# A change to a kernel

A Trainium2 kernel in Tile for eight cores. Each change is traced through the code before it is run; then its result is given, and at the end why.

## The inputs

From the reference program:

~~~python
kernel_name = 'mk_sandwich_d2_jaxref_r4_d745db'
~~~

The reference program's inputs, by name, type and shape, before any split over the cores:

~~~text
L0_attn_x: bfloat16 [4, 1024, 256]
L0_attn_wq: bfloat16 [256, 256]
L0_attn_bq: bfloat16 [256]
L0_attn_wk: bfloat16 [256, 256]
L0_attn_bk: bfloat16 [256]
L0_attn_wv: bfloat16 [256, 256]
L0_attn_bv: bfloat16 [256]
L0_attn_wo: bfloat16 [256, 256]
L0_attn_bo: bfloat16 [256]
L0_ffn_sg_w: bfloat16 [512, 256]
L0_ffn_su_w: bfloat16 [512, 256]
L0_ffn_sd_w: bfloat16 [256, 512]
L0_ffn_router_w: bfloat16 [8, 256]
L0_ffn_routing_bias: bfloat16 [8]
L0_ffn_wg: bfloat16 [8, 512, 256]
L0_ffn_wu: bfloat16 [8, 512, 256]
L0_ffn_wd: bfloat16 [8, 256, 512]
L1_attn_Wq: bfloat16 [256, 256]
L1_attn_bq: bfloat16 [256]
L1_attn_Wk: bfloat16 [256, 64]
L1_attn_bk: bfloat16 [64]
L1_attn_Wv: bfloat16 [256, 64]
L1_attn_bv: bfloat16 [64]
L1_attn_Wo: bfloat16 [256, 256]
L1_attn_bo: bfloat16 [256]
L1_ffn_gate_w: bfloat16 [8, 256]
L1_ffn_W1: bfloat16 [8, 384, 256]
L1_ffn_W2: bfloat16 [8, 256, 192]
L1_ffn_Ws1: bfloat16 [768, 256]
L1_ffn_Ws2: bfloat16 [256, 384]
~~~

## The kernel

This version passes the check below.

~~~python
import concourse.bass as bass
import concourse.tile as tile
from concourse import mybir
from concourse.masks import make_identity
BF = mybir.dt.bfloat16
F32 = mybir.dt.float32
FR = mybir.dt.float32r
ALU = mybir.AluOpType
ACT = mybir.ActivationFunctionType
AX = mybir.AxisListType
RG = [list(range(8))]
SHIFT = 160.0
DEN_LO = 1e-30
DEN_HI = 1e30
def input_shard_spec():
    r8 = ("core_a", "core_b", "hbm")
    r4 = ("core_a", "core_b")
    return {
        "L0_attn_x": (None, r8, None),
        "L0_ffn_wg": (r8, None, None),
        "L0_ffn_wu": (r8, None, None),
        "L0_ffn_wd": (r8, None, None),
        "L0_ffn_sg_w": (r4, "hbm"),
        "L0_ffn_su_w": (r4, "hbm"),
        "L0_ffn_sd_w": ("hbm", r4),
        "L1_ffn_W1": (r8, None, None),
        "L1_ffn_W2": (r8, None, None),
    }
def kernel(tc, ins, outs):
    nc = tc.nc
    out = outs[0]
    with tc.sbuf_pool(name="cst", bufs=1) as cst, tc.sbuf_pool(name="wk", bufs=2) as wk, tc.sbuf_pool(
        name="wk3", bufs=3
    ) as wk3, tc.sbuf_pool(name="wk8", bufs=7) as wk8, tc.psum_pool(name="psc", bufs=2) as psc, tc.psum_pool(name="pgen", bufs=2) as pgen, tc.psum_pool(
        name="pacc", bufs=1
    ) as pacc, tc.psum_pool(name="pav", bufs=1) as pav:
        def ct(shape, dt, name):
            return cst.tile(shape, dt, name=name)
        with tc.manual_schedule():
            emit(tc, nc, ins, out, cst, wk, wk3, wk8, psc, pgen, pacc, pav)
def emit(tc, nc, ins, out, cst, wk, wk3, wk8, psc, pgen, pacc, pav):
    def ct(shape, dt, name):
        return cst.tile(shape, dt, name=name)
    kp = "(k p) n -> p k n"
    DMA = nc.sync.dma_start
    x0 = ct([128, 4, 256], BF, "x0")
    wkv = ct([128, 2, 512], BF, "wkv")
    bkvr = ct([1, 512], BF, "bkvr")
    bqr = ct([1, 256], BF, "bqr")
    bor = ct([1, 256], BF, "bor")
    wq0 = ct([128, 2, 256], BF, "wq0")
    wo0 = ct([128, 2, 256], BF, "wo0")
    sgu = ct([128, 3, 128], BF, "sgu")
    wg = ct([128, 4, 256], BF, "wg")
    wu = ct([128, 4, 256], BF, "wu")
    wd = ct([128, 2, 512], BF, "wd")
    row = "(o n) -> o n"
    DMA2 = nc.scalar.dma_start
    DMA(out=x0[:, 0, :], in_=ins["L0_attn_x"][0, :, :])
    DMA2(out=x0[:, 1, :], in_=ins["L0_attn_x"][1, :, :])
    DMA(out=x0[:, 2, :], in_=ins["L0_attn_x"][2, :, :])
    DMA2(out=x0[:, 3, :], in_=ins["L0_attn_x"][3, :, :])
    DMA2(out=wkv[:, :, 0:256], in_=ins["L0_attn_wk"][:, :].rearrange(kp, p=128))
    DMA(out=wkv[:, :, 256:512], in_=ins["L0_attn_wv"][:, :].rearrange(kp, p=128))
    DMA(out=bkvr[:, 0:256], in_=ins["L0_attn_bk"][:].rearrange(row, o=1))
    DMA(out=bkvr[:, 256:512], in_=ins["L0_attn_bv"][:].rearrange(row, o=1))
    DMA(out=wg[:], in_=ins["L0_ffn_wg"][0, :, :].rearrange(kp, p=128))
    DMA(out=wu[:], in_=ins["L0_ffn_wu"][0, :, :].rearrange(kp, p=128))
    DMA(out=wd[:], in_=ins["L0_ffn_wd"][0, :, :].rearrange(kp, p=128))
    DMA(out=sgu[:, 0, :], in_=ins["L0_ffn_sg_w"][:, :])
    DMA(out=sgu[:, 1, :], in_=ins["L0_ffn_su_w"][:, :])
    DMA(out=sgu[:, 2, :], in_=ins["L0_ffn_sd_w"][:, :])
    DMA(out=wq0[:], in_=ins["L0_attn_wq"][:, :].rearrange(kp, p=128))
    DMA(out=bqr[:], in_=ins["L0_attn_bq"][:].rearrange(row, o=1))
    DMA(out=wo0[:], in_=ins["L0_attn_wo"][:, :].rearrange(kp, p=128))
    DMA(out=bor[:], in_=ins["L0_attn_bo"][:].rearrange(row, o=1))
    rw = ct([8, 256], BF, "rw")
    rb = ct([128, 8], BF, "rb")
    gw = ct([8, 256], BF, "gw")
    DMA(out=rw[:], in_=ins["L0_ffn_router_w"][:, :])
    DMA(out=rb[:], in_=ins["L0_ffn_routing_bias"][:].partition_broadcast(128))
    DMA(out=gw[:], in_=ins["L1_ffn_gate_w"][:, :])
    wq1r = ct([128, 2, 256], BF, "wq1r")
    wk1r = ct([128, 2, 64], BF, "wk1r")
    wv1 = ct([128, 2, 64], BF, "wv1")
    wo1 = ct([128, 2, 256], BF, "wo1")
    bo1 = ct([128, 256], BF, "bo1")
    bv1 = ct([128, 64], BF, "bv1")
    brq = ct([4, 4, 32], BF, "brq")
    brk = ct([1, 4, 32], BF, "brk")
    def loads1():
        DMA(out=wq1r[:], in_=ins["L1_attn_Wq"][:, :].rearrange(kp, p=128))
        DMA(out=wk1r[:], in_=ins["L1_attn_Wk"][:, :].rearrange(kp, p=128))
        DMA(out=wv1[:], in_=ins["L1_attn_Wv"][:, :].rearrange(kp, p=128))
        DMA(out=brq[:, :, 0:16], in_=ins["L1_attn_bq"][:].rearrange("(h g d) -> g h d", h=4, g=4))
        DMA(out=brk[0:1, :, 0:16], in_=ins["L1_attn_bk"][:].rearrange("(o h d) -> o h d", o=1, h=4))
        DMA(out=wo1[:], in_=ins["L1_attn_Wo"][:, :].rearrange(kp, p=128))
        DMA(out=bo1[:], in_=ins["L1_attn_bo"][:].partition_broadcast(128))
        DMA(out=bv1[:], in_=ins["L1_attn_bv"][:].partition_broadcast(128))
    nhalf = ct([128, 1], F32, "nhalf")
    nc.gpsimd.memset(nhalf[:], -0.5)
    ident = ct([128, 128], BF, "ident")
    make_identity(nc, ident[:])
    ones = ct([1, 512], BF, "ones")
    nc.vector.memset(ones[:], 1.0)
    identf = ct([128, 128], F32, "identf")
    nc.vector.tensor_copy(identf[:], ident[:])
    onef = ct([128, 1], F32, "onef")
    nc.vector.memset(onef[:], 1.0)
    mask = ct([128, 8], F32, "mask")
    with nc.allow_low_precision("0/1 mask"):
        nc.vector.reduce_sum(mask[:], ident[:].rearrange("p (h e) -> p h e", e=16), axis=AX.X)
    nc.vector.memset(brq[:], 0.0)
    nc.vector.memset(brk[:], 0.0)
    nc.vector.memset(brq[:, :, 16:17], -SHIFT)
    nc.vector.memset(brk[:, :, 16:17], 1.0)
    loads1()
    wo0f = ct([128, 2, 256], FR, "wo0f")
    wq1 = ct([128, 2, 4, 4, 32], BF, "wq1")
    wk1 = ct([128, 2, 4, 32], BF, "wk1")
    def gen(dt=F32, n=512):
        return pgen.tile([128, n], dt, name="gen")
    def sct():
        return psc.tile([128, 2, 512], F32, name="sc")
    def hop(n):
        for _ in range(n):
            yield
    def transp(dst, src, np_=128):
        nc.tensor.transpose(dst, src, ident[0:np_, 0:np_])
    def copy(act, o, s):
        if act:
            nc.scalar.copy(o, s)
        else:
            nc.vector.tensor_copy(o, s)
    def stats(src):
        st = wk8.tile([128, 6], F32, name="st")
        mv = wk8.tile([128, 2], F32, name="mv")
        ve = wk8.tile([128, 1], F32, name="ve")
        rs = wk8.tile([128, 1], F32, name="rs")
        nc.vector.bn_stats(st[:], src)
        nc.vector.bn_aggr(mv[:], st[:])
        nc.gpsimd.tensor_scalar(ve[:], mv[:, 1:2], 1e-5, 1.0, ALU.add, ALU.mult)
        nc.gpsimd.tensor_tensor(rs[:], ve[:], nhalf[:], ALU.pow)
        return mv, rs
    def ln_tile(dst, src, mv, rs):
        nc.vector.tensor_scalar(dst, src, mv[:, 0:1], rs[:], ALU.subtract, ALU.mult)
    def drain(g):
        for _ in g:
            pass
    def seq(*gs):
        for g in gs:
            yield from g
    def par(main, *sides, finish=True):
        acc = [0.0] * len(sides)
        live = [True] * len(sides)
        for _ in main:
            for k, (g, rate) in enumerate(sides):
                acc[k] += rate
                while live[k] and acc[k] >= 1:
                    acc[k] -= 1
                    live[k] = next(g, "end") != "end"
            yield
        gs = [g for k, (g, _) in enumerate(sides) if live[k] and (finish is True or k < finish)]
        while gs:
            gs = [g for g in gs if next(g, "end") != "end"]
            yield
    warm = gen()
    for k in range(30):
        nc.tensor.matmul(warm[:, 0:128], ident[:], ident[:], start=True, stop=True)
    xT0 = ct([128, 2, 512], BF, "xT0")
    kvc = ct([128, 4, 2, 17], F32, "kvc")
    qT0 = ct([128, 2, 512], FR, "qT0")
    ln0 = [stats(x0[:, b, :]) for b in range(4)]
    def l0_in(b):
        xn = wk3.tile([128, 256], BF, name="xn")
        ln_tile(xn[:], x0[:, b, :], *ln0[b])
        tp = gen(BF, 1024)
        for kk in range(2):
            transp(tp[:, kk * 128 : kk * 128 + 128], xn[:, kk * 128 : kk * 128 + 128])
        copy(
            b % 2,
            xT0[:, :, b * 128 : b * 128 + 128],
            tp[:, 0:256].rearrange("p (k t) -> p k t", k=2),
        )
    def l0_kv(p):
        ps = sct()
        for i in range(2):
            b = 2 * p + i
            for kk in range(2):
                nc.tensor.matmul(
                    ps[:, i, :], xT0[:, kk, b * 128 : b * 128 + 128], wkv[:, kk, :], start=kk == 0, stop=False
                )
            nc.tensor.matmul(ps[:, i, :], ones[:, 0:128], bkvr[:], start=False, stop=True)
        kf = wk.tile([128, 2, 256], BF, name="ct")
        vf = wk.tile([128, 2, 2, 129], BF, name="kve")
        mn = wk.tile([128, 2, 256], F32, name="wb")
        ex = wk.tile([128, 2, 256], F32, name="wb1")
        nc.gpsimd.memset(vf[:, :, :, 128:129], 1.0)
        nc.scalar.activation(mn[:], ps[:, :, 0:256], ACT.Relu, scale=-1.0)
        nc.scalar.activation(ex[:], mn[:], ACT.Exp, scale=-1.0)
        nc.scalar.copy(vf[:, :, :, 0:128], ps[:, :, 256:512].rearrange("p b (j n) -> p b j n", j=2))
        nc.vector.scalar_tensor_tensor(kf[:], ps[:, :, 0:256], 0.0, ex[:], ALU.max, ALU.add)
        return kf, vf
    def l0_state(b, kf, vf):
        ps = gen()
        for j in range(2):
            nc.tensor.matmul(
                ps[:, j * 129 : j * 129 + 129],
                kf[:, b % 2, j * 128 : j * 128 + 128],
                vf[:, b % 2, j, :],
                start=j == 0,
                stop=True,
                skip_group_check=True,
            )
        tm = wk.tile([128, 2, 8, 16], F32, name="tm")
        p3 = ps[:, 0:258].rearrange("p (j n) -> p j n", j=2)
        nc.vector.tensor_tensor(
            tm[:],
            p3[:, :, 0:128].rearrange("p j (h e) -> p j h e", e=16),
            mask[:].unsqueeze(1).unsqueeze(3).to_broadcast([128, 2, 8, 16]),
            ALU.mult,
        )
        nc.vector.reduce_sum(kvc[:, b, :, 0:16], tm[:].rearrange("p j h e -> p j e h"), axis=AX.X)
        nc.vector.tensor_copy(kvc[:, b, :, 16], p3[:, :, 128])
    mym = [ct([128, n], BF, "mym%d" % i) for i, n in enumerate((1152, 768, 1536))]
    evm = [ct([128, 8, n], BF, "evm%d" % i) for i, n in enumerate((1152, 768, 1536))]
    mysh, evsh = mym[0][:, 0:384], evm[0][:, :, 0:384]
    myw = [mym[0][:, 384:1152], mym[1][:], mym[2][:, 0:768], mym[2][:, 768:1536]]
    evw = [evm[0][:, :, 384:1152], evm[1][:], evm[2][:, :, 0:768], evm[2][:, :, 768:1536]]
    myl = ct([128, 1280], BF, "myl")
    def w0_share():
        ps = pacc.tile([128, 1024], BF, name="acc")
        for k, a in enumerate((0, 2, 1)):
            transp(ps[:, k * 128 : k * 128 + 128], sgu[:, a, :])
        nc.scalar.copy(mysh[:, 0:256], ps[:, 0:256])
        nc.scalar.mul(mysh[:, 256:384], ps[:, 256:384], 0.5)
    def w0_expert(i):
        ps = (pav if i % 2 == 0 else pacc).tile([128, 1024], BF, name="av" if i % 2 == 0 else "acc")
        for kk in range(2):
            ks = slice(kk * 128, kk * 128 + 128)
            transp(ps[:, kk * 128 : kk * 128 + 128], wg[:, i, ks])
            transp(ps[:, 256 + kk * 128 : 384 + kk * 128], wu[:, i, ks])
            transp(ps[:, 512 + kk * 128 : 640 + kk * 128], wd[:, kk, i * 128 : i * 128 + 128])
        copy(i % 2 == 0, myw[i], ps[:, 0:768])
    def l0_q(j):
        ps = gen()
        js = slice(j * 128, j * 128 + 128)
        for kk in range(2):
            nc.tensor.matmul(ps[:], wq0[:, kk, js], xT0[:, kk, :], start=kk == 0, stop=False)
        nc.tensor.matmul(ps[:], bqr[:, js], ones[:], start=False, stop=True)
        mq = wk.tile([128, 512], F32, name="wb")
        eq = wk.tile([128, 512], F32, name="wb1")
        nc.scalar.activation(mq[:], ps[:], ACT.Relu, scale=-1.0)
        nc.scalar.activation(eq[:], mq[:], ACT.Exp, scale=-1.0)
        nc.vector.scalar_tensor_tensor(qT0[:, j, :], ps[:], 0.0, eq[:], ALU.max, ALU.add)
    l0_in(0)
    l0_in(1)
    l0_in(2)
    l0_in(3)
    kv0 = l0_kv(0)
    kv1 = l0_kv(1)
    w0_expert(0)
    w0_share()
    l0_state(0, *kv0)
    l0_state(1, *kv0)
    w0_expert(1)
    l0_state(2, *kv1)
    l0_state(3, *kv1)
    w0_expert(2)
    w0_expert(3)
    kva = ct([128, 8, 136], F32, "evl")
    dsts = [kva] + evm
    srcs = [kvc[:].rearrange("p b j e -> p (b j e)")] + [m[:] for m in mym]
    with tc.collective(replica_groups=RG, shared_outs=[e[:] for e in dsts], sems=4) as cc:
        incs = [
            cc.remote_dma_broadcast_einops(d[:], m, remote_sem=cc.sems[k], repeat="R p f -> S p R f")
            for k, (d, m) in enumerate(zip(dsts, srcs))
        ]
        for k, d in enumerate(dsts):
            cc.wait_inc(cc.sems[k], incs[k], acquire=[d[:]])
    def gather(dst, src):
        with tc.collective(replica_groups=RG, shared_outs=[dst[:]], sems=1) as cc:
            (rsem,) = cc.sems
            inc = cc.remote_dma_broadcast_einops(dst[:], src[:], remote_sem=rsem, repeat="R p f -> S p R f")
            cc.wait_inc(rsem, inc, acquire=[dst[:]])
    l0_q(0)
    l0_q(1)
    rwT = ct([128, 2, 8], F32, "rwT")
    gwT = ct([128, 2, 8], F32, "gwT")
    ps = gen(BF, 1024)
    for kk in range(2):
        ks = slice(kk * 128, kk * 128 + 128)
        transp(ps[:, kk * 8 : kk * 8 + 8], rw[:, ks], 8)
        transp(ps[:, 16 + kk * 8 : 24 + kk * 8], gw[:, ks], 8)
    nc.scalar.copy(rwT[:].rearrange("p k e -> p (k e)"), ps[:, 0:16])
    nc.scalar.copy(gwT[:].rearrange("p k e -> p (k e)"), ps[:, 16:32])
    nc.scalar.copy(wo0f[:], wo0[:])
    xr = ct([128, 4, 256], F32, "xr")
    xT = ct([128, 2, 512], BF, "xT")
    def chain(b, src, xin, rT, lg_of, act, lag):
        mv1, rs1 = stats(src)
        yield from hop(lag)
        t = wk.tile([128, 256], F32, name="ct")
        nmr = wk8.tile([128, 1], F32, name="nmr")
        nc.vector.scalar_tensor_tensor(t[:], src, rs1[:], xin, ALU.mult, ALU.add)
        nc.vector.scalar_tensor_tensor(nmr[:], mv1[:, 0:1], -1.0, rs1[:], ALU.mult, ALU.mult)
        mv2, rs2 = stats(t[:])
        nc.gpsimd.tensor_scalar(xr[:, b, :], t[:], 1.0, nmr[:], ALU.mult, ALU.add)
        yield from hop(lag)
        bt = slice(b * 128, b * 128 + 128)
        if rT is None:
            xf = wk.tile([128, 256], BF, name="xfb")
            ln_tile(xf[:], t[:], mv2, rs2)
            yield from hop(lag)
            ps = gen(BF, 1024)
            for kk in range(2):
                transp(ps[:, kk * 128 : kk * 128 + 128], xf[:, kk * 128 : kk * 128 + 128])
            copy(act, xT[:, :, bt], ps[:, 0:256].rearrange("p (k t) -> p k t", k=2))
            yield from hop(lag)
            return
        xf = wk.tile([128, 256], F32, name="xf")
        ln_tile(xf[:], t[:], mv2, rs2)
        yield from hop(lag)
        ps = gen()
        for kk in range(2):
            nc.tensor.transpose(ps[:, kk * 128 : kk * 128 + 128], xf[:, kk * 128 : kk * 128 + 128], identf[:])
        xTf = wk.tile([128, 2, 128], F32, name="tm")
        nc.vector.tensor_copy(xTf[:], ps[:, 0:256].rearrange("p (k t) -> p k t", k=2))
        if act:
            nc.scalar.copy(xT[:, :, bt], ps[:, 0:256].rearrange("p (k t) -> p k t", k=2))
        else:
            nc.gpsimd.tensor_copy(xT[:, :, bt], xTf[:])
        yield from hop(lag)
        ps = gen()
        for kk in range(2):
            nc.tensor.matmul(ps[:, 0:8], xTf[:, kk, :], rT[:, kk, :], start=kk == 0, stop=kk == 1)
        yield from lg_of(b, ps[:, 0:8])
    xw, wbs = {}, {}
    wts0 = [ct([128, 8], BF, "wts%d" % b) for b in range(4)]
    def bcast_w(dst, lhs, act):
        n = len(lhs)
        for q in range(0, n, 4):
            m = min(4, n - q)
            ps = gen()
            for k in range(m):
                nc.tensor.matmul(
                    ps[:, k * 128 : k * 128 + 128], lhs[q + k], ident[:], start=k == 0, stop=True, skip_group_check=True
                )
            copy(act, dst[:, q : q + m, :].rearrange("p e t -> p (e t)"), ps[:, 0 : m * 128])
            yield
    def small(n, dt=F32):
        return wk8.tile([128, 8], dt, name=n)
    def route0(act, lag=1):
        def f(b, lp):
            lg, th, pr, pm, m8 = small("lg"), small("th8"), small("pr"), small("pm"), small("m8")
            sm = wk8.tile([128, 1], F32, name="sm")
            wts = wts0[b]
            nc.vector.tensor_tensor(lg[:], lp, rb[:], ALU.add)
            nc.scalar.activation(th[:], lg[:], ACT.Tanh, scale=0.5)
            nc.vector.max(m8[:], lg[:])
            yield from hop(lag)
            nc.vector.tensor_scalar(pr[:], th[:], 1.0, None, ALU.add)
            nc.vector.scalar_tensor_tensor(pm[:], lg[:], m8[:, 1:2], pr[:], ALU.is_ge, ALU.mult)
            nc.vector.reduce_sum(sm[:], pm[:], axis=AX.X)
            nc.vector.reciprocal(sm[:], sm[:])
            nc.vector.tensor_scalar(wts[:], pm[:], sm[:], 0.5, ALU.mult, ALU.mult)
            yield
        return f
    def scale_x(b, act):
        wb = wk.tile([128, 8, 128], BF, name="wb")
        yield from bcast_w(wb, [wts0[b][:, e : e + 1].to_broadcast([128, 128]) for e in range(8)], act)
        xw[b] = wk.tile([128, 8, 2, 128], BF, name="xw")
        for e in range(8):
            nc.gpsimd.tensor_tensor(
                xw[b][:, e, :, :],
                xT[:, :, b * 128 : b * 128 + 128],
                wb[:, e : e + 1, :].to_broadcast([128, 2, 128]),
                ALU.mult,
            )
            if e % 2:
                yield
    def route1(act, lag):
        def f(b, lp):
            lg, pr, pm, m8, nm = small("lg"), small("pr"), small("pm"), small("m8"), small("th8")
            sm = wk8.tile([128, 1], F32, name="sm")
            wts = small("wts", BF)
            nc.vector.tensor_copy(lg[:], lp)
            nc.vector.max(m8[:], lg[:])
            nc.vector.tensor_scalar(nm[:], lg[:], m8[:, 0:1], None, ALU.subtract)
            nc.scalar.activation(pr[:], nm[:], ACT.Exp)
            yield from hop(lag)
            nc.vector.reduce_sum(sm[:], pr[:], axis=AX.X)
            nc.vector.scalar_tensor_tensor(pm[:], lg[:], m8[:, 1:2], pr[:], ALU.is_ge, ALU.mult)
            nc.vector.reciprocal(sm[:], sm[:])
            nc.vector.tensor_scalar(wts[:], pm[:], sm[:], 0.5, ALU.mult, ALU.mult)
            wr = wk.tile([128, 8, 64], BF, name="wr")
            nc.gpsimd.tensor_copy(wr[:], wts[:].unsqueeze(2).to_broadcast([128, 8, 64]))
            yield from hop(lag)
            lhs = []
            for p in range(4):
                for k in range(2):
                    lhs.append(wts[:, 2 * p + k : 2 * p + k + 1].to_broadcast([128, 128]))
                lhs.append(wr[:, 2 * p : 2 * p + 2, :].rearrange("p a c -> p (a c)"))
            wbs[b] = wk.tile([128, 12, 128], BF, name="xw" if b >= 2 else "wb1")
            yield from bcast_w(wbs[b], lhs, act)
        return f
    def ffn(units, silu, tiles, acc):
        n = len(units)
        hs = {}
        def gu(t):
            gl, ul, sc, _ = units[t]
            w = len(gl) * 128
            ps = tiles(t)
            first = True
            for side, lst in ((0, gl), (1, ul)):
                for s, (l0, l1, r0, r1) in enumerate(lst):
                    o = ps[:, side * w + s * 128 : side * w + s * 128 + 128]
                    nc.tensor.matmul(o, l0, r0, start=first, stop=False, skip_group_check=True)
                    nc.tensor.matmul(o, l1, r1, start=False, stop=True, skip_group_check=True)
                    first = False
            aa = wk3.tile([128, 256], BF, name="aa")
            hh = wk8.tile([128, 256], BF, name="hh")
            if silu:
                nc.scalar.activation(aa[:, 0:w], ps[:, 0:w], ACT.Silu)
            else:
                th = wk3.tile([128, 256], BF, name="th")
                nc.scalar.activation(th[:, 0:w], ps[:, 0:w], ACT.Tanh, scale=0.5)
                nc.vector.scalar_tensor_tensor(aa[:, 0:w], th[:, 0:w], 1.0, ps[:, 0:w], ALU.add, ALU.mult)
            if silu:
                nc.vector.scalar_tensor_tensor(hh[:, 0:w], aa[:, 0:w], 2.0, ps[:, w : 2 * w], ALU.mult, ALU.mult)
            else:
                nc.vector.tensor_tensor(hh[:, 0:w], aa[:, 0:w], ps[:, w : 2 * w], ALU.mult)
            if sc is not None:
                nc.gpsimd.tensor_tensor(hh[:, 0:w], hh[:, 0:w], sc, ALU.mult)
            hs[t] = hh
        def down(t):
            ds = units[t][3]
            hh = hs.pop(t)
            for s, d in enumerate(ds):
                nc.tensor.matmul(
                    acc[:],
                    hh[:, s * 128 : s * 128 + 128],
                    d,
                    start=(t == 0 and s == 0),
                    stop=(t == n - 1 and s == len(ds) - 1),
                    skip_group_check=True,
                )
        done = 0
        for t in range(n):
            gu(t)
            if t >= min(5, n - 2):
                for _ in range(2):
                    if done < t - 1:
                        down(done)
                        done += 1
            yield
        while done < n:
            down(done)
            done += 1
            yield
    def gen_tiles(t):
        return gen()
    def mix_tiles(t):
        return sct()[:, 0, :] if t % 2 else gen()
    accs = {}
    def ffn0(b, silu, tiles):
        bt = slice(b * 128, b * 128 + 128)
        x0r = (xT[:, 0, bt], xT[:, 1, bt])
        units = []
        for ip in range(2):
            g, u, d = [], [], []
            for i in (2 * ip, 2 * ip + 1):
                g.append((evsh[:, 2 * i, 0:128], evsh[:, 2 * i + 1, 0:128]) + x0r)
                u.append((evsh[:, 2 * i, 256:384], evsh[:, 2 * i + 1, 256:384]) + x0r)
                d.append(evsh[:, 2 * i : 2 * i + 2, 128:256])
            units.append((g, u, None, d))
        for ip in range(2):
            for e in range(8):
                xe = (xw[b][:, e, 0, :], xw[b][:, e, 1, :])
                g, u, d = [], [], []
                for i in (2 * ip, 2 * ip + 1):
                    W = evw[i]
                    g.append((W[:, e, 0:128], W[:, e, 128:256]) + x0r)
                    u.append((W[:, e, 256:384], W[:, e, 384:512]) + xe)
                    d.append(W[:, e, 512:768])
                units.append((g, u, None, d))
        accs[b] = pacc.tile([128, 256], F32, name="acc")
        yield from ffn(units, silu, tiles, accs[b])
    KV = ct([128, 8, 136], FR, "KV")
    def l0_out(b, act, lag):
        kvs = wk8.tile([128, 2, 17], F32, name="kvs")
        nc.vector.reduce_sum(
            kvs[:].rearrange("p j e -> p (j e)"),
            kva[:, :, b * 34 : b * 34 + 34].rearrange("p r f -> p f r"),
            axis=AX.X,
        )
        for j in range(2):
            nc.vector.tensor_tensor(
                KV[:, 2 * b + j, 0:128].rearrange("p (h e) -> p h e", e=16),
                mask[:].unsqueeze(2).to_broadcast([128, 8, 16]),
                kvs[:, j, 0:16].unsqueeze(1).to_broadcast([128, 8, 16]),
                ALU.mult,
            )
        nc.vector.tensor_tensor(
            KV[:, 2 * b : 2 * b + 2, 128:136],
            mask[:].unsqueeze(1).to_broadcast([128, 2, 8]),
            kvs[:, :, 16].unsqueeze(2).to_broadcast([128, 2, 8]),
            ALU.mult,
        )
        yield from hop(lag)
        ps = gen()
        for j in range(2):
            nc.tensor.matmul(
                ps[:, j * 136 : j * 136 + 136],
                qT0[:, j, b * 128 : b * 128 + 128],
                KV[:, b * 2 + j, :],
                start=j == 0,
                stop=True,
                skip_group_check=True,
            )
        zz = wk8.tile([128, 2, 8], F32, name="zz")
        z = wk8.tile([128, 2, 8], F32, name="z")
        pv = ps[:, 0:272].rearrange("p (j f) -> p j f", j=2)
        nc.vector.tensor_scalar(zz[:], pv[:, :, 128:136], 1e-6, None, ALU.add)
        nc.vector.reciprocal(z[:], zz[:])
        att = wk.tile([128, 256], F32, name="mn")
        nc.vector.tensor_tensor(
            att[:].rearrange("p (j h e) -> p j h e", j=2, e=16),
            pv[:, :, 0:128].rearrange("p j (h e) -> p j h e", e=16),
            z[:].unsqueeze(3).to_broadcast([128, 2, 8, 16]),
            ALU.mult,
        )
        yield from hop(lag)
        tp = gen()
        for j in range(2):
            nc.tensor.transpose(tp[:, j * 128 : j * 128 + 128], att[:, j * 128 : j * 128 + 128], identf[:])
        aT = wk.tile([128, 256], FR, name="ex")
        copy(act, aT[:], tp[:, 0:256])
        yield from hop(lag)
        ps = sct()[:, 0, :]
        for j in range(2):
            nc.tensor.matmul(ps[:, 0:256], aT[:, j * 128 : j * 128 + 128], wo0f[:, j, :], start=j == 0, stop=False)
        nc.tensor.matmul(ps[:, 0:256], ones[:, 0:128], bor[:], start=False, stop=True)
        yield
        yield from chain(b, ps[:, 0:256], x0[:, b, :], rwT, route0(act, lag), act, lag)
    bq1T = ct([128, 4], F32, "bq1T")
    bk1T = ct([128, 1], F32, "bk1T")
    s4 = ct([128, 4, 256], F32, "s4")
    kve, q1 = {}, {}
    def att_setup():
        nc.gpsimd.memset(wq1[:], 0.0)
        nc.gpsimd.memset(wk1[:], 0.0)
        for kk in range(2):
            nc.gpsimd.tensor_copy(
                wq1[:, kk, :, :, 0:16], wq1r[:, kk, :].rearrange("p (h g d) -> p g h d", h=4, g=4)
            )
            nc.gpsimd.tensor_copy(wk1[:, kk, :, 0:16], wk1r[:, kk, :].rearrange("p (h d) -> p h d", h=4))
        ps = gen(BF, 1024)
        transp(ps[:, 0:4], brq[:].rearrange("g h d -> g (h d)"), 4)
        transp(ps[:, 4:5], brk[:].rearrange("g h d -> g (h d)"), 1)
        nc.vector.tensor_copy(bq1T[:], ps[:, 0:4])
        nc.vector.tensor_copy(bk1T[:], ps[:, 4:5])
        yield
    def att_pre(b, lag):
        bt = slice(b * 128, b * 128 + 128)
        kvm = wk.tile([128, 196], BF, name="kvm")
        kve[b] = (cst if b == 2 else wk).tile([128, 8, 196], BF, name="qT0" if b == 2 else "kve")
        q1[b] = (cst if b == 2 else wk).tile([128, 4, 128], BF, name="wkv" if b == 2 else "q1")
        nc.gpsimd.memset(kvm[:, 128:196], 1.0)
        ps = gen()
        for kk in range(2):
            nc.tensor.matmul(
                ps[:, 0:128], wk1[:, kk, :, :].rearrange("p h d -> p (h d)"), xT[:, kk, bt], start=kk == 0, stop=kk == 1, skip_group_check=True
            )
        for kk in range(2):
            nc.tensor.matmul(ps[:, 128:192], xT[:, kk, bt], wv1[:, kk, :], start=False, stop=kk == 1, skip_group_check=True)
        nc.vector.tensor_scalar(kvm[:, 0:128], ps[:, 0:128], bk1T[:, 0:1], None, ALU.add)
        nc.vector.tensor_tensor(
            kvm[:, 128:196].rearrange("p (h e) -> p h e", e=17)[:, :, 0:16],
            ps[:, 128:192].rearrange("p (h d) -> p h d", d=16),
            bv1[:].rearrange("p (h d) -> p h d", d=16),
            ALU.add,
        )
        gather(kve[b], kvm)
        yield
        ps = gen()
        for g in range(4):
            for kk in range(2):
                nc.tensor.matmul(
                    ps[:, g * 128 : g * 128 + 128],
                    wq1[:, kk, g, :, :].rearrange("p h d -> p (h d)"),
                    xT[:, kk, bt],
                    start=(g == 0 and kk == 0),
                    stop=kk == 1,
                    skip_group_check=True,
                )
        nc.vector.tensor_tensor(
            q1[b][:],
            ps[:].rearrange("p (g t) -> p g t", g=4),
            bq1T[:].unsqueeze(2).to_broadcast([128, 4, 128]),
            ALU.add,
        )
        yield
    avs, ats, bads = {}, {}, {}
    mxf = ct([128, 4, 32], F32, "wo0")
    fb = ct([128, 1024], BF, "x0")
    eef, qg, kc = fb[:, 0:512], fb[:, 512:640], fb[:, 640:836]
    def att(b, fill, prev=None):
        ees = {}
        def score(t):
            c, hp = t // 2, t % 2
            ps = sct()
            for i in range(fill):
                nc.tensor.matmul(ps[:, i % 2, :], ident[:], xT0[:, 0, :], start=True, stop=True)
            for i in range(2):
                h = hp * 2 + i
                hs = slice(32 * h, 32 * h + 32)
                nc.tensor.matmul(
                    ps[:, i, :],
                    kve[b][hs, c, 0:128],
                    q1[b][hs, :, :].rearrange("p g t -> p (g t)"),
                    start=True,
                    stop=True,
                )
            ees[t] = wk3.tile([128, 2, 4, 128], BF, name="ee")
            nc.scalar.activation(
                ees[t][:].rearrange("p s g t -> p (s g t)"), ps[:].rearrange("p s n -> p (s n)"), ACT.Exp, scale=0.25
            )
        def value(t):
            c, hp = t // 2, t % 2
            ee = ees.pop(t)
            for i in range(8):
                h, g = 2 * hp + i // 4, i % 4
                o = (g * 4 + h) * 17
                nc.tensor.matmul(
                    av[:, o : o + 17],
                    ee[:, i // 4, i % 4, :],
                    kve[b][:, c, 128 + 17 * h : 145 + 17 * h],
                    start=(t == 0 and i == 0),
                    stop=(c == 7),
                    skip_group_check=True,
                )
        score(0)
        if prev is not None:
            score(1)
            yield from hop(1)
            yield from att_safe(prev, 2)
        av = pav.tile([128, 512], F32, name="av")
        for t in range(16):
            if t < 15 and (t or prev is None):
                score(t + 1)
            if t:
                value(t - 1)
            yield
        value(15)
        avc = avs[b] = wk.tile([128, 16, 17], F32, name="avc")
        nc.vector.tensor_copy(avc[:].rearrange("p n e -> p (n e)"), av[:, 0:272])
        d = avc[:, :, 16]
        lim = wk.tile([128, 16], F32, name="lim")
        if b % 2 == 0:
            bads[b // 2] = wk.tile([128, 2, 16], F32, name="bad")
        nc.vector.tensor_scalar(lim[:], d, DEN_LO, DEN_HI, ALU.max, ALU.min)
        nc.vector.tensor_tensor(bads[b // 2][:, b % 2, :], lim[:], d, ALU.not_equal)
    fbt, ready = [None], {}
    def att_safe(pair, lag):
        ps = gen()
        nc.tensor.matmul(
            ps[0:1, 0:32], onef[:], bads[pair][:].rearrange("p b n -> p (b n)"), start=True, stop=True
        )
        flag = wk.tile([1, 1], mybir.dt.int32, name="flag")
        nc.vector.reduce_max(flag[:], ps[0:1, 0:32], axis=AX.X)
        yield from hop(lag)
        E = mybir.EngineType
        rv = nc.values_load(flag[:], engines=[E.PE, E.Activation, E.DVE, E.SP, E.Pool], min_val=0, max_val=2048)
        with tc.If(rv > 0):
            fbt[0] = pav.tile([128, 512], F32, name="av")
            att_true_max(2 * pair)
            att_true_max(2 * pair + 1)
        for b in (2 * pair, 2 * pair + 1):
            a3 = avs[b]
            rc = wk.tile([128, 16], F32, name="rc")
            nc.vector.reciprocal(rc[:], a3[:, :, 16])
            at = ats[b] = wk.tile([128, 256], BF, name="att")
            nc.vector.tensor_tensor(
                at[:].rearrange("p (n e) -> p n e", e=16),
                a3[:, :, 0:16],
                rc[:].unsqueeze(2).to_broadcast([128, 16, 16]),
                ALU.mult,
            )
        yield
    def att_true_max(b):
        kv, q, avc = kve[b], q1[b], avs[b]
        ps = fbt[0]
        nc.vector.memset(mxf[:], 0.0)
        nc.vector.memset(avc[:], 0.0)
        with tc.For_i(0, 4, 1, hint_engines=(), iteration_sync="staggered") as g:
            gs = bass.ds(g, 1)
            nc.vector.tensor_copy(qg, q[:, gs, :].rearrange("p o t -> p (o t)"))
            for h in range(4):
                hs = slice(32 * h, 32 * h + 32)
                for i in range(2):
                    nc.tensor.matmul(ps[:], qg[hs, :], kv[hs, 4 * i : 4 * i + 4, 0:128], start=True, stop=True)
                    nc.vector.reduce_max(mxf[:, h, 17 + i : 18 + i], ps[:], axis=AX.X)
            nc.vector.tensor_tensor(mxf[:, :, 16], mxf[:, :, 17], mxf[:, :, 18], ALU.max)
            nc.vector.memset(mxf[:, :, 17:19], 0.0)
            nc.tensor.transpose(ps[:, 0:128], mxf[:].rearrange("p h d -> p (h d)"), identf[:])
            nc.vector.tensor_tensor(q[:, gs, :], q[:, gs, :], ps[:, 0:128].unsqueeze(1), ALU.subtract)
        with tc.For_i(0, 8, 1, hint_engines=(), iteration_sync="staggered") as c:
            nc.vector.tensor_copy(kc, kv[:, bass.ds(c, 1), :].rearrange("p o n -> p (o n)"))
            for h in range(4):
                hs = slice(32 * h, 32 * h + 32)
                nc.tensor.matmul(
                    ps[:], kc[hs, 0:128], q[hs, :, :].rearrange("p g t -> p (g t)"), start=True, stop=True
                )
                nc.scalar.activation(eef, ps[:], ACT.Exp, scale=0.25)
                for g in range(4):
                    nc.tensor.matmul(
                        ps[:, g * 17 : g * 17 + 17],
                        eef[:, g * 128 : g * 128 + 128],
                        kc[:, 128 + 17 * h : 145 + 17 * h],
                        start=True,
                        stop=True,
                    )
                s4v = avc[:].rearrange("p (g h) e -> p h g e", h=4)[:, h]
                nc.vector.tensor_tensor(s4v, s4v, ps[:, 0:68].rearrange("p (g e) -> p g e", e=17), ALU.add)
    def att_post(b, act, lag):
        while b not in ats:
            yield
        yield from hop(lag)
        at = ats[b]
        tp = gen(BF, 1024)
        for j in range(2):
            transp(tp[:, j * 128 : j * 128 + 128], at[:, j * 128 : j * 128 + 128])
        aT = wk.tile([128, 256], BF, name="aT")
        copy(act, aT[:], tp[:, 0:256])
        yield from hop(lag)
        po = gen()
        for j in range(2):
            nc.tensor.matmul(po[:, 0:256], aT[:, j * 128 : j * 128 + 128], wo1[:, j, :], start=j == 0, stop=j == 1)
        nc.vector.tensor_tensor(s4[:, b, :], po[:, 0:256], bo1[:], ALU.add)
        yield
        yield from chain(b, s4[:, b, :], xr[:, b, :], gwT, route1(act, lag), act, lag)
        ready[b] = True
    evl = ct([128, 8, 1280], BF, "evl")
    w1 = ct([128, 3, 256], BF, "wg")
    w2 = ct([128, 2, 256], BF, "wu")
    ws1 = ct([128, 6, 256], BF, "ws1")
    ws2 = ct([128, 2, 384], BF, "wd")
    s1T = ct([128, 2, 768], BF, "s1T")
    s2T = ct([128, 3, 256], BF, "s2T")
    w2t = ct([128, 4, 256], BF, "w2t")
    tails = ct([128, 2, 2, 8, 64], BF, "tails")
    def l1_loads():
        DMA(out=w1[:], in_=ins["L1_ffn_W1"][0, :, :].rearrange(kp, p=128))
        w2src = ins["L1_ffn_W2"][0, :, :].rearrange(kp, p=128)
        DMA(out=w2[:, :, 0:192], in_=w2src)
        DMA(out=w2[:, :, 192:256], in_=w2src[:, :, 128:192])
        DMA(out=ws1[:], in_=ins["L1_ffn_Ws1"][:, :].rearrange(kp, p=128))
        DMA(out=ws2[:], in_=ins["L1_ffn_Ws2"][:, :].rearrange(kp, p=128))
    def l1_weights():
        ps = gen(BF, 1024)
        for kk in range(2):
            ks = slice(kk * 128, kk * 128 + 128)
            o = kk * 128
            transp(ps[:, o : o + 128], w1[:, 0, ks])
            tb = 512 + kk * 128
            transp(ps[:, tb : tb + 128], w1[:, 1, ks])
            transp(ps[:, 256 + o : 384 + o], w1[:, 2, ks])
        nc.scalar.copy(myl[:, 0:256], ps[:, 0:256])
        yt = ps[:, 512:768].rearrange("p (k c) -> p k c", k=2)
        y2 = ps[:, 256:512].rearrange("p (k c) -> p k c", k=2)
        d0 = myl[:, 256:512].rearrange("p (k c) -> p k c", k=2)
        nc.scalar.copy(myl[:, 512:640].rearrange("p (k c) -> p k c", k=2), yt[:, :, 0:64])
        nc.scalar.copy(d0[:, :, 0:64], yt[:, :, 64:128])
        nc.scalar.copy(d0[:, :, 64:128], y2[:, :, 0:64])
        nc.scalar.copy(myl[:, 640:768].rearrange("p (k c) -> p k c", k=2), y2[:, :, 64:128])
        yield
        ps = gen(BF, 1024)
        for hh in range(2):
            transp(ps[:, hh * 128 : hh * 128 + 128], w2[:, hh, 0:128])
            transp(ps[:, 256 + hh * 128 : 384 + hh * 128], w2[:, hh, 128:256])
        nc.scalar.copy(myl[:, 768:1280], ps[:, 0:512])
        gather(evl, myl)
        yield
        for kk in range(2):
            ks = slice(kk * 128, kk * 128 + 128)
            ps = gen(BF, 1024)
            for m in range(6):
                transp(ps[:, m * 128 : m * 128 + 128], ws1[:, m, ks])
            nc.scalar.mul(s1T[:, kk, 0:384], ps[:, 0:384], 0.5)
            nc.scalar.copy(s1T[:, kk, 384:768], ps[:, 384:768])
            yield
        ps = gen(BF, 1024)
        for hh in range(2):
            for m in range(3):
                transp(ps[:, m * 256 + hh * 128 : m * 256 + hh * 128 + 128], ws2[:, hh, m * 128 : m * 128 + 128])
        nc.scalar.copy(s2T[:].rearrange("p m d -> p (m d)"), ps[:, 0:768])
        yield
    def l1_tails():
        for p in range(4):
            nc.gpsimd.tensor_copy(w2t[0:64, p, :], evl[0:64, 2 * p, 1024:1280])
            nc.gpsimd.tensor_copy(w2t[64:128, p, :], evl[64:128, 2 * p + 1, 1024:1280])
            nc.gpsimd.tensor_copy(tails[:, p // 2, p % 2, :, :], evl[:, :, 512 + p * 64 : 576 + p * 64])
            yield
    def ffn1(b, silu, tiles):
        bt = slice(b * 128, b * 128 + 128)
        xr0 = (xT[:, 0, bt], xT[:, 1, bt])
        wb = wbs[b]
        subs = []
        for m in range(3):
            ms = slice(m * 128, m * 128 + 128)
            gs = slice(384 + m * 128, 512 + m * 128)
            subs.append(((s1T[:, 0, gs], s1T[:, 1, gs]) + xr0, (s1T[:, 0, ms], s1T[:, 1, ms]) + xr0, s2T[:, m, :]))
        for p in range(4):
            for t in range(2):
                e = 2 * p + t
                subs.append(
                    (
                        (evl[:, e, 256:384], evl[:, e, 384:512]) + xr0,
                        (evl[:, e, 0:128], evl[:, e, 128:256]) + xr0,
                        evl[:, e, 768:1024],
                    )
                )
            pr = slice(2 * p, 2 * p + 2)
            subs.append(
                (
                    tuple(tails[:, 1, kk, pr, :].rearrange("p a c -> p (a c)") for kk in range(2)) + xr0,
                    tuple(tails[:, 0, kk, pr, :].rearrange("p a c -> p (a c)") for kk in range(2)) + xr0,
                    w2t[:, p, :],
                )
            )
        parts = [(0, 2), (2, 3)] + [(k, k + 2) for k in range(3, 15, 2)]
        units = []
        for a, z in parts:
            sc = None if a < 3 else wb[:, a - 3 : z - 3, :].rearrange("p a t -> p (a t)")
            s = subs[a:z]
            units.append(([k[0] for k in s], [k[1] for k in s], sc, [k[2] for k in s]))
        accs[b] = pacc.tile([128, 256], F32, name="acc")
        yield from ffn(units, silu, tiles, accs[b])
    def out_post(b):
        acc = accs[b]
        mv, rs = stats(acc[:])
        yield
        ys = wk.tile([128, 256], F32, name="ct")
        ob = wk.tile([128, 256], BF, name="ob")
        oall = ct([128, 8, 256], BF, "KV")
        ln_tile(ys[:], acc[:], mv, rs)
        nc.vector.tensor_tensor(ob[:], ys[:], xr[:, b, :], ALU.add)
        gather(oall, ob)
        yield
        DMA(out=out[b, :, :].rearrange("(r p) f -> p r f", p=128), in_=oall[:])
    def wait(b):
        while b not in ready:
            yield
    def post0(b, act, lag):
        yield from hop(lag - 1)
        yield from chain(b, accs[b][:], xr[:, b, :], None, None, act, lag)
        yield from att_pre(b, lag)
    l1_loads()
    drain(
        par(
            l0_out(0, True, 1),
            (l0_out(1, True, 1), 1),
            (seq(hop(3), l0_out(2, True, 1)), 1),
            (seq(hop(3), l0_out(3, True, 1)), 1),
            (att_setup(), 0.5),
        )
    )
    drain(scale_x(0, True))
    drain(par(ffn0(0, True, mix_tiles), (scale_x(1, True), 0.4), (l1_weights(), 0.3)))
    drain(par(ffn0(1, True, mix_tiles), (post0(0, True, 2), 1), (scale_x(2, True), 0.4)))
    drain(
        par(
            att(0, 0),
            (ffn0(2, False, gen_tiles), 1.2),
            (post0(1, False, 2), 1),
            (scale_x(3, False), 0.5),
            (l1_tails(), 0.25),
        )
    )
    drain(par(att(1, 0), (ffn0(3, False, gen_tiles), 1.2), (post0(2, False, 2), 1)))
    f1 = seq(wait(0), ffn1(0, False, gen_tiles), out_post(0), wait(1), ffn1(1, False, gen_tiles), out_post(1))
    drain(
        par(
            att(2, 0, 0),
            (post0(3, False, 2), 1),
            (att_post(0, False, 2), 1.3),
            (att_post(1, False, 2), 1.3),
            (f1, 0.7),
            finish=3,
        )
    )
    drain(par(att(3, 1), (f1, 0.7), finish=0))
    drain(
        par(
            seq(att_safe(1, 2), att_post(2, True, 1)),
            (att_post(3, True, 1), 1),
            (f1, 1.5),
        )
    )
    drain(ffn1(2, True, mix_tiles))
    drain(par(ffn1(3, True, mix_tiles), (out_post(2), 0.5)))
    drain(out_post(3))
~~~

## The check

Each version is built for the chip and then run in the instruction-level simulator with its race detector on. The run must end, and the outputs must be finite and agree with the reference within bounds. A version can fail by a data race, a semaphore race, a deadlock, NaN or inf, wrong values, a read of memory that it has not written, or a refusal by the build. The simulator fills memory that was never written with NaN and refuses most reads of bytes that still belong to an earlier tile. Tile gives a tile its slot at its first write; tiles of one tag take their slots in the order in which the code first writes them, while other ready work may be reordered; a deadlock over slots is found when the kernel is built. The race detector takes semaphore waits and drains, with what follows from them, as order. Queue order serves between TensorE's matmuls and transposes, except in the row-tile case below; on another engine it does not order a compute instruction's write after an earlier compute instruction's read, whatever the distance. It also counts as data races, when nothing orders them, two engines on one PSUM bank and 32-partition quadrant, reads included; two matmuls from different row tiles of one tiling mode into one bank and quadrant; and two Pool instructions in which different Q7 cores both read or both write the same 16 partitions, the cores being counted from each operand's start partition. A wait on an engine's compute instruction covers its earlier compute instructions. Most reads of SBUF or PSUM bytes last written under another tensor's name are refused, padding included.

## Change 1, to the kernel above

~~~diff
--- before.py
+++ after.py
@@ -83,7 +83,7 @@
     wq1r = ct([128, 2, 256], BF, "wq1r")
     wk1r = ct([128, 2, 64], BF, "wk1r")
     wv1 = ct([128, 2, 64], BF, "wv1")
-    wo1 = ct([128, 2, 256], BF, "wo1")
+    wo1 = ct([128, 4, 256], BF, "wo1")
     bo1 = ct([128, 256], BF, "bo1")
     bv1 = ct([128, 64], BF, "bv1")
     brq = ct([4, 4, 32], BF, "brq")
@@ -94,7 +94,12 @@
         DMA(out=wv1[:], in_=ins["L1_attn_Wv"][:, :].rearrange(kp, p=128))
         DMA(out=brq[:, :, 0:16], in_=ins["L1_attn_bq"][:].rearrange("(h g d) -> g h d", h=4, g=4))
         DMA(out=brk[0:1, :, 0:16], in_=ins["L1_attn_bk"][:].rearrange("(o h d) -> o h d", o=1, h=4))
-        DMA(out=wo1[:], in_=ins["L1_attn_Wo"][:, :].rearrange(kp, p=128))
+        nc.gpsimd.memset(wo1[:], 0.0)
+        for h in range(4):
+            DMA(
+                out=wo1[32 * h : 32 * h + 16, :, :],
+                in_=ins["L1_attn_Wo"][64 * h : 64 * h + 64, :].rearrange("(g e) n -> e g n", e=16),
+            )
         DMA(out=bo1[:], in_=ins["L1_attn_bo"][:].partition_broadcast(128))
         DMA(out=bv1[:], in_=ins["L1_attn_bv"][:].partition_broadcast(128))
     nhalf = ct([128, 1], F32, "nhalf")
@@ -547,7 +552,11 @@
     bk1T = ct([128, 1], F32, "bk1T")
     s4 = ct([128, 4, 256], F32, "s4")
     kve, q1 = {}, {}
+    sel = ct([128, 4, 32], FR, "sel")
     def att_setup():
+        nc.gpsimd.tensor_copy(
+            sel[:], ident[:].rearrange("p (h j) -> p h j", j=32)[:, :, 16:17].to_broadcast([128, 4, 32])
+        )
         nc.gpsimd.memset(wq1[:], 0.0)
         nc.gpsimd.memset(wk1[:], 0.0)
         for kk in range(2):
@@ -563,10 +572,10 @@
         yield
     def att_pre(b, lag):
         bt = slice(b * 128, b * 128 + 128)
-        kvm = wk.tile([128, 196], BF, name="kvm")
-        kve[b] = (cst if b == 2 else wk).tile([128, 8, 196], BF, name="qT0" if b == 2 else "kve")
-        q1[b] = (cst if b == 2 else wk).tile([128, 4, 128], BF, name="wkv" if b == 2 else "q1")
-        nc.gpsimd.memset(kvm[:, 128:196], 1.0)
+        kvm = wk.tile([128, 212], BF, name="kvm")
+        kve[b] = (cst if b == 2 else wk).tile([128, 8, 212], BF, name="qT0" if b == 2 else "kve")
+        q1[b] = (cst if b == 2 else wk).tile([128, 4, 128], BF, name="mym1" if b == 2 else "q1")
+        nc.gpsimd.memset(kvm[:, 128:212], 1.0)
         ps = gen()
         for kk in range(2):
             nc.tensor.matmul(
@@ -604,7 +613,7 @@
     avs, ats, bads = {}, {}, {}
     mxf = ct([128, 4, 32], F32, "wo0")
     fb = ct([128, 1024], BF, "x0")
-    eef, qg, kc = fb[:, 0:512], fb[:, 512:640], fb[:, 640:836]
+    eef, qg, kc = fb[:, 0:512], fb[:, 512:640], fb[:, 640:852]
     def att(b, fill, prev=None):
         ees = {}
         def score(t):
@@ -629,14 +638,13 @@
         def value(t):
             c, hp = t // 2, t % 2
             ee = ees.pop(t)
-            for i in range(8):
-                h, g = 2 * hp + i // 4, i % 4
-                o = (g * 4 + h) * 17
+            for i in range(2):
+                h = 2 * hp + i
                 nc.tensor.matmul(
-                    av[:, o : o + 17],
-                    ee[:, i // 4, i % 4, :],
-                    kve[b][:, c, 128 + 17 * h : 145 + 17 * h],
-                    start=(t == 0 and i == 0),
+                    av[32 * h : 32 * h + 32, :],
+                    kve[b][:, c, 128 + 17 * h : 160 + 17 * h],
+                    ee[:, i, :, :].rearrange("p g t -> p (g t)"),
+                    start=(c == 0),
                     stop=(c == 7),
                     skip_group_check=True,
                 )
@@ -653,20 +661,28 @@
                 value(t - 1)
             yield
         value(15)
-        avc = avs[b] = wk.tile([128, 16, 17], F32, name="avc")
-        nc.vector.tensor_copy(avc[:].rearrange("p n e -> p (n e)"), av[:, 0:272])
-        d = avc[:, :, 16]
-        lim = wk.tile([128, 16], F32, name="lim")
-        if b % 2 == 0:
-            bads[b // 2] = wk.tile([128, 2, 16], F32, name="bad")
-        nc.vector.tensor_scalar(lim[:], d, DEN_LO, DEN_HI, ALU.max, ALU.min)
-        nc.vector.tensor_tensor(bads[b // 2][:, b % 2, :], lim[:], d, ALU.not_equal)
+        avs[b] = cst.tile([128, 512], FR, name="mym2" if b % 2 else "mym0")
+        nc.vector.tensor_copy(avs[b][:], av[:])
     fbt, ready = [None], {}
     def att_safe(pair, lag):
         ps = gen()
-        nc.tensor.matmul(
-            ps[0:1, 0:32], onef[:], bads[pair][:].rearrange("p b n -> p (b n)"), start=True, stop=True
-        )
+        for k in range(2):
+            for g in range(4):
+                nc.tensor.matmul(
+                    ps[:, k * 16 + g * 4 : k * 16 + g * 4 + 4],
+                    avs[2 * pair + k][:, g * 128 : g * 128 + 128],
+                    sel[:, :, 0],
+                    start=(k == 0 and g == 0),
+                    stop=True,
+                    skip_group_check=True,
+                )
+        lim = wk.tile([128, 32], F32, name="lim")
+        bad = wk.tile([128, 32], F32, name="bad")
+        nc.vector.tensor_scalar(lim[:], ps[:, 0:32], DEN_LO, DEN_HI, ALU.max, ALU.min)
+        nc.vector.tensor_tensor(bad[:], lim[:], ps[:, 0:32], ALU.not_equal)
+        yield from hop(lag)
+        ps = gen()
+        nc.tensor.matmul(ps[0:1, 0:32], onef[:], bad[:], start=True, stop=True)
         flag = wk.tile([1, 1], mybir.dt.int32, name="flag")
         nc.vector.reduce_max(flag[:], ps[0:1, 0:32], axis=AX.X)
         yield from hop(lag)
@@ -677,16 +693,12 @@
             att_true_max(2 * pair)
             att_true_max(2 * pair + 1)
         for b in (2 * pair, 2 * pair + 1):
-            a3 = avs[b]
-            rc = wk.tile([128, 16], F32, name="rc")
-            nc.vector.reciprocal(rc[:], a3[:, :, 16])
-            at = ats[b] = wk.tile([128, 256], BF, name="att")
-            nc.vector.tensor_tensor(
-                at[:].rearrange("p (n e) -> p n e", e=16),
-                a3[:, :, 0:16],
-                rc[:].unsqueeze(2).to_broadcast([128, 16, 16]),
-                ALU.mult,
-            )
+            ps = gen()
+            nc.tensor.matmul(ps[:], sel[:].rearrange("p h j -> p (h j)"), avs[b][:], start=True, stop=True)
+            rc = ct([128, 512], F32, "wkv")
+            nc.vector.reciprocal(rc[:], ps[:])
+            at = ats[b] = wk.tile([128, 512], BF, name="aT")
+            nc.vector.tensor_tensor(at[:], avs[b][:], rc[:], ALU.mult)
         yield
     def att_true_max(b):
         kv, q, avc = kve[b], q1[b], avs[b]
@@ -713,30 +725,19 @@
                     ps[:], kc[hs, 0:128], q[hs, :, :].rearrange("p g t -> p (g t)"), start=True, stop=True
                 )
                 nc.scalar.activation(eef, ps[:], ACT.Exp, scale=0.25)
-                for g in range(4):
-                    nc.tensor.matmul(
-                        ps[:, g * 17 : g * 17 + 17],
-                        eef[:, g * 128 : g * 128 + 128],
-                        kc[:, 128 + 17 * h : 145 + 17 * h],
-                        start=True,
-                        stop=True,
-                    )
-                s4v = avc[:].rearrange("p (g h) e -> p h g e", h=4)[:, h]
-                nc.vector.tensor_tensor(s4v, s4v, ps[:, 0:68].rearrange("p (g e) -> p g e", e=17), ALU.add)
+                hs = slice(32 * h, 32 * h + 32)
+                nc.tensor.matmul(ps[hs, :], kc[:, 128 + 17 * h : 160 + 17 * h], eef, start=True, stop=True)
+                nc.vector.tensor_tensor(avc[hs, :], avc[hs, :], ps[hs, :], ALU.add)
     def att_post(b, act, lag):
         while b not in ats:
             yield
         yield from hop(lag)
         at = ats[b]
-        tp = gen(BF, 1024)
-        for j in range(2):
-            transp(tp[:, j * 128 : j * 128 + 128], at[:, j * 128 : j * 128 + 128])
-        aT = wk.tile([128, 256], BF, name="aT")
-        copy(act, aT[:], tp[:, 0:256])
-        yield from hop(lag)
         po = gen()
-        for j in range(2):
-            nc.tensor.matmul(po[:, 0:256], aT[:, j * 128 : j * 128 + 128], wo1[:, j, :], start=j == 0, stop=j == 1)
+        for g in range(4):
+            nc.tensor.matmul(
+                po[:, 0:256], at[:, g * 128 : g * 128 + 128], wo1[:, g, :], start=g == 0, stop=g == 3
+            )
         nc.vector.tensor_tensor(s4[:, b, :], po[:, 0:256], bo1[:], ALU.add)
         yield
         yield from chain(b, s4[:, b, :], xr[:, b, :], gwT, route1(act, lag), act, lag)
@@ -890,7 +891,7 @@
             finish=3,
         )
     )
-    drain(par(att(3, 1), (f1, 0.7), finish=0))
+    drain(par(att(3, 0), (f1, 1.0), finish=0))
     drain(
         par(
             seq(att_safe(1, 2), att_post(2, True, 1)),
~~~

### Trace

1. Hunks in order.
 - `wo1` grows from [128,2,256] to [128,4,256].
 - Its single load becomes a Pool memset plus four DMAs, each of 16 partitions.
 - New `sel` [128,4,32] FR, written in `att_setup` from `ident`.
 - `kvm`/`kve` rows grow from 196 to 212. `q1[2]` moves from tag `wkv` to `mym1`.
 - `kc` becomes `fb[:, 640:852]`.
 - `value` writes the transposed product into `av[32h:32h+32, :]`.
 - `avs[b]` is FR [128,512] on tags `mym0`/`mym2`. The denominator test moves into `att_safe`.
 - `att_safe` broadcasts denominators through `sel`; `rc` takes tag `wkv`, `at` takes `aT`.
 - `att_true_max` accumulates in the new layout.
 - `att_post` drops the transposes and makes four matmuls with `wo1[:, g, :]`.
 - The `att(3)` phase changes fill and rate.

2. `wo1` coverage. The memset zeroes all 128 partitions. Then DMA h writes partitions 32h..32h+15 from `Wo[64h:64h+64]`, viewed `(g e) n -> e g n`, shape [16,4,256]. Destination `wo1[32h:32h+16, :, :]` has the same shape. Memset and DMAs overlap, and Tile orders the overlapping writes. Partitions 32h+16..32h+31 stay 0. Coverage closes. The row mapping remains: `wo1[32h+e, g, :] = Wo[64h + 16g + e]`. This is carried to step 8.

3. `sel`. `ident` is split into 4 blocks of 32 columns; element 16 of block h is 1 only at p = 32h+16. So `sel[p,h,j] = 1` iff p = 32h+16, for every j. All 512 bytes per partition are written before any `att_safe`, since `att_setup` runs in the first `par`. The write goes to an FR tile, as with `KV`. Closed.

4. `kvm` and `value` widths. For h=0 the stationary slice is columns 128:160; for h=3 it is 179:211, inside 212. Columns 196:212 come from the memset to 1.0, and the gather copies all 212. Output row 32h+16 is column 128+17h+16, a ones column, so it is the denominator. Rows 32h+17..32h+31 hold the next head's first 15 values (ones for h=3), finite.
 The `start` flag: trip t=0 (c=0, hp=0) starts quadrants 0 and 1; t=1 (c=0, hp=1) starts quadrants 2 and 3; t=2..13 accumulate; t=14 and 15 (c=7) finish. Could the start of quadrant 1 clear quadrant 0? The Trainium skill's PSUM page makes the zero region the bank times the quadrants written, so each start clears only its own quadrant. K is 128 throughout, so the writes differ by column tile, not row tile. One output is 512 fp32, exactly a bank. Closed.

5. Tags and lifetimes.
 - `mym0` holds 2304 bytes, `mym2` 3072; `avs` needs 2048. Their earlier tiles end at the broadcast.
 - `avs[0]` is last read in `att_safe(0)`, inside `att(2)` before its `av` is made; `avs[2]` is first written at the end of `att(2)`. `avs[1]` and `avs[3]` follow the same order.
 - `mym1` holds 1536 bytes against 1024 for `q1[2]`. `qT0` holds 4096 against 8·212·2 = 3392.
 - `rc` needs 2048 and `wkv` has 2048. Its second use waits only on the first multiply, written just before it.
 - `aT` has two slots: `ats[0]`, `ats[1]`, then `ats[2]`, `ats[3]` after the `finish=3` phase has completed both earlier `att_post` generators.
 No slot cycle appears. Space: `wo1` +1024, `sel` +512, `kve` +512, `aT` +1024, `kvm` and `lim` +192, against removed `avc` 2176, `att` 1024, `rc` 128. The net is about zero.

6. `att_safe`. The four matmuls per k give `ps[t, k*16+g*4+h] = avs[32h+16, g*128+t]`. Columns are disjoint, the first has `start`, and the others find clear bits and overwrite. All 32 columns are written before `lim` and `bad` read them. The second `gen()` is a fresh tile, and neither PSUM tile is read after a hop. The moving operand `sel[:, :, 0]` has stride 32 in FR; the Trainium skill does not state a restriction against that, so some build risk stays open. The broadcast matmul gives row (h,j) the denominator of head h, so `at = avs/den` on every row. `DEN_LO` still guards the zero case. No NaN arises, and padding rows meet zero rows of `wo1`.

7. `att_true_max`. `eef` [128,512] is the moving operand, `kc` columns 128+17h:160+17h stationary, output `ps[hs, :]`. The next score matmul overwrites `ps` after the DVE add has read it, a dependency Tile tracks on this tensor. `avc[hs]` and `ps[hs]` share a quadrant, with only one SBUF input. `kc` copies 212 from 212. Closed.

8. Does the new row order of Wo agree with the old one?
 Old path: `o = (g * 4 + h) * 17`, so `avc` index n = 4g+h, and `at[:, 16n + e]` holds head (h,g) at feature 64g + 16h + e. The two 128-column transposes keep this: block j, partition p is feature 128j+p. Old `wo1` was loaded with `"(k p) n -> p k n"`, so partition p of block j is Wo row 128j+p. Head (h,g), element e therefore met `Wo[64g + 16h + e]`.
 New path: `at[32h+e, g*128+t]` meets `wo1[32h+e, g]`, which by step 2 is `Wo[64h + 16g + e]`.
 First case h=0,g=0,e=0: old 0, new 0. Case h=0,g=1: old 64, new 16. Case h=1,g=2: old 64·2+16 = 144, new 64+32 = 96. Case h=3,g=3: both 240. Only the four heads with h=g agree; twelve of sixteen take another head's rows.

9. Is something else permuted to compensate? `wq1` is still loaded by `"p (h g d) -> p g h d"`, `bq` by `(h g d)`, and `value` still reads ee group g and key head h. The diff touches neither load, and its new `value` keeps this pairing. The query columns are ordered (h g), while the passing code's output features are ordered (g h). The new load uses the query order for the output. The passing code meets the reference, so (g h) is what the reference uses.

10. Could the effect be hidden? `s4` enters `chain`, where `stats(src)` normalizes it and adds it to the residual at unit scale, then feeds the gate and FFN. Even if attention were nearly uniform, values would differ by h, and h and g are swapped. Only a dominating `bo` could mask it, and nothing printed suggests that.

11. The last hunk sets fill to 0 and the rate to 1.0, with `finish=0`; `f1` resumes in the next `par`. Only pacing changes.

12. Ranking. The certain fault is the swap of h and g in the rows of Wo: finite, wrong attention projections on every token of layer 1. Lesser risk: a build refusal on the strided FR moving operand. No race, slot cycle or unwritten read was found. The forecast is an end-to-end run whose outputs disagree with the reference.

Verdict before the run: it gives wrong values (chance of passing: 5 in 100).

### Result

The version was refused by the build.

~~~text
AssertionError: memset: ap has dtype dt.float32r, which MEMSET cannot write (the compiler back end fails NEFF generation with NCC_IXCG864, an ISA check); memset a float32 bitcast of the access pattern instead, ap.bitcast(dt.float32), which fills it with the constant's float32 bits (a float32r matmul truncates the low 12 mantissa bits of whatever the tile holds)
~~~

## Trying a fix

The message says that a memset is given a `float32r` access pattern, which MEMSET cannot write. Change 1 makes `avs[b]` an `FR` tile, and `att_true_max` takes it as `avc` and still runs `nc.vector.memset(avc[:], 0.0)`; the old `avc` was `F32`. No other memset has an `FR` target: `sel` is written by a copy. The repair must zero the same bytes through a float32 view and leave the tile `FR` for the matmuls with `sel`, so the bitcast belongs at the memset. Behind this stands the fault of step 8: the new load gives head (h, g) the rows 64h+16g+e of Wo, while the passing code uses 64g+16h+e. It needs mending at the load, the only line that fixes that row order.

~~~diff
--- before.py
+++ after.py
@@ -99,5 +99,5 @@
             DMA(
                 out=wo1[32 * h : 32 * h + 16, :, :],
-                in_=ins["L1_attn_Wo"][64 * h : 64 * h + 64, :].rearrange("(g e) n -> e g n", e=16),
+                in_=ins["L1_attn_Wo"][:, :].rearrange("(g x) n -> x g n", g=4)[16 * h : 16 * h + 16, :, :],
             )
         DMA(out=bo1[:], in_=ins["L1_attn_bo"][:].partition_broadcast(128))
@@ -705,5 +705,5 @@
         ps = fbt[0]
         nc.vector.memset(mxf[:], 0.0)
-        nc.vector.memset(avc[:], 0.0)
+        nc.vector.memset(avc[:].bitcast(F32), 0.0)
         with tc.For_i(0, 4, 1, hint_engines=(), iteration_sync="staggered") as g:
             gs = bass.ds(g, 1)
~~~

The float32 view zeroes all 512 columns, and 0.0 has the same bits in both types. The load now puts `Wo[64g + 16h + e]` at `wo1[32h + e, g]`, a [16, 4, 256] source as before, so all sixteen heads meet their old rows. No space is added. What remains is what the early refusal hid: the strided `FR` operand `sel[:, :, 0]`, slot reuse on `mym0` and `mym2`, and the total space. A pass is more likely than not. Chance of passing: 70 in 100.

The patched version passed the check.

The pass confirms that the build accepts the patched memset and that the outputs agree with the reference; the patched version was not run on a chip. The patch cures the fault for the check and gives up no overlap and no part of the change. Neither hunk was run alone, so the pass does not by itself prove the row swap, and it does not show whether the flag ever led into `att_true_max`.

## Why change 1 failed

The deciding rule comes from the message: a MEMSET may not write float32r, and the build raises this as an assertion. The `tc.If(rv > 0)` does not spare the line, because the instructions of its arm are built whatever the flag will hold. Before the change the same line was safe because its tile was F32.

The second fault has its own rule: a projection's weight rows must be in the order of the features that meet them at the matmul. The passing code's `o = (g * 4 + h) * 17` sets that order, with g outside h. The refusal came before any value, so no run shows the swap by itself.

On a chip. The build refuses this version, so no program exists and nothing reaches a chip.

The trace in hindsight. Step 7 went wrong. It covered `att_true_max` by `eef`, `kc` and the add, and closed without the memset at the head of the function, although step 1 had already noted that `avs[b]` is now FR. The printed kernel gave hints: every other memset has a BF or F32 tile, and the FR tiles `qT0`, `KV`, `wo0f` and `aT` are written by copies or arithmetic only.

Step 6 looked for build risk in the strided FR operand `sel[:, :, 0]`. The patched version leaves that operand alone and passed, so it was no ground for refusal.

Steps 8 and 9 found a second fault, the h and g swap in `wo1`. Its arithmetic recounts correctly, and the patched version mends that load. The wrong values were not run; step 12 ranked them first, although a build refusal precedes any value.

To carry over. When a change gives a tile a new dtype, follow the tile through every alias, including fallback arms and lines that the diff does not show, and check that each instruction writing it may write that dtype; here MEMSET may not write float32r.
